# A change to a kernel

A Trainium2 kernel in raw Bass. Each change is traced through the code before it is run; then its result is given, and at the end why.

## The inputs

From the reference program:

~~~python
kernel_name = 'mk_adaln_attn_ffn_d1_seqx_r4_589c89'
~~~

The reference program's inputs, by name, type and shape:

~~~text
x: float32 [8, 512, 256]
fside_16xSxS_0: float32 [16, 512, 512]
cond_64: float32 [8, 64]
mask_BxS_bk0: bool [8, 512]
L0_cond_g_in: float32 [256]
L0_cond_null_attn_bias: float32 [16]
L0_cond_Wq: float32 [256, 1024]
L0_cond_Wkv: float32 [256, 128]
L0_cond_Wo: float32 [1024, 256]
L0_cond_g_out: float32 [256]
L0_attn_Wq: float32 [256, 256]
L0_attn_bq: float32 [256]
L0_attn_Wdown: float32 [256, 64]
L0_attn_bdown: float32 [64]
L0_attn_Wup: float32 [64, 512]
L0_attn_bup: float32 [512]
L0_attn_Wout: float32 [256, 256]
L0_attn_bout: float32 [256]
L0_cond2_wt: float32 [8, 256]
L0_cond2_wg: float32 [8, 64]
L0_cond2_w_gate: float32 [8, 256, 128]
L0_cond2_w_up: float32 [8, 256, 128]
L0_cond2_w_down: float32 [8, 128, 256]
L0_cond2_sw_gate: float32 [256, 256]
L0_cond2_sw_up: float32 [256, 256]
L0_cond2_sw_down: float32 [256, 256]
L0_ffn_in_proj_w: float32 [768, 256]
L0_ffn_in_proj_b: float32 [768]
L0_ffn_out_proj_w: float32 [256, 256]
L0_ffn_out_proj_b: float32 [256]
L0_ffn_ln1_g: float32 [256]
L0_ffn_ln1_b: float32 [256]
L0_ffn_ln2_g: float32 [256]
L0_ffn_ln2_b: float32 [256]
L0_ffn_w_group: float32 [256, 4]
L0_ffn_b_group: float32 [4]
L0_ffn_w_expert: float32 [4, 256, 2]
L0_ffn_b_expert: float32 [4, 2]
L0_ffn_w1: float32 [8, 256, 512]
L0_ffn_b1: float32 [8, 512]
L0_ffn_w2: float32 [8, 512, 256]
L0_ffn_b2: float32 [8, 256]
~~~

## The kernel

This version passes the check below. Parts that the changes do not touch are left out, as marked.

~~~python
from contextlib import ExitStack
import numpy as np
import concourse.bass as bass
from concourse import mybir
F32 = mybir.dt.float32
F32R = mybir.dt.float32r
I32 = mybir.dt.int32
U8 = mybir.dt.uint8
BF16 = mybir.dt.bfloat16
ALU = mybir.AluOpType
ACT = mybir.ActivationFunctionType
AX = mybir.AxisListType.X
P = 128
NB = 8
S = 512
NT = 4
D = 256
H = 16
DH = 64
NN = NB * NT
EPS = 1e-5
NEG = -1.0e30
CAUSAL = [0, 128, 384, 768, 1280]
VN = DH + H
HB = 32
LOTS = ([(0, 0), (0, 1), (1, 1)], [(kt, 2) for kt in range(3)], [(kt, 3) for kt in range(4)])
E8, M = 8, 128
NS_E = 2 * NN + E8
CAP = NN * P
F = 512
NS_H = NN + E8 - 1
ROW = D + 2
class Dry:
    def op(self, *a, **k):
        return self
# ... lines 36 to 38 left out
    def value_load(self, *a, **k):
        return 0
class Counts:
    def __init__(self, nc, ctx):
        self.nc, self.ctx = nc, ctx
        self.sem, self.value, self.real = {}, {}, False
        self.idle, self.over, self.count, self.landed = {True: [], False: []}, set(), {}, []
        self.born, self.part = {}, 0
    def begin(self, name):
        idle = self.idle[name[:2] == "i_"]
        self.sem[name] = idle.pop(0) if idle else self._new()
        self.value[name] = {}
        self.born[name] = self.part
    def _new(self):
        i = len(self.count)
        self.count[i] = 0
        return (i, self.ctx.enter_context(self.nc.semaphore(f"s{i}")))
    def did(self, name, *key):
        step = 16 if name[:2] in ("d_", "i_") else 1
        if not self.real:
            if name not in self.sem:
                self.begin(name)
            assert name not in self.over, name
            i = self.sem[name][0]
            self.count[i] += step
            assert key not in self.value[name], (name, key)
            self.value[name][key] = self.count[i]
        return self.sem[name][1], step
    def mark(self):
        self.landed.append([(name, *list(v)[-1]) for name, v in self.value.items() if name[:2] in ("d_", "i_")])
    def retire(self, last, kept=()):
        for name in list(self.sem):
            if name not in self.over and self.born[name] <= last and not name.startswith(kept):
                self.over.add(name)
                self.idle[name[:2] == "i_"].append(self.sem[name])
class Waits:
    def __init__(self, e, counts):
        self.e, self.c, self.seen = e, counts, {}
# ... lines 77 to 94 left out
    def __init__(self, ap, *over):
        self.ap, self.over = ap, list(over)
class Use:
    def __init__(self, i, cell):
        self.i, self.ap, self.room = i, cell.ap, cell.over
class Ring:
    def __init__(self, cells):
        self.cells = [c if isinstance(c, Cell) else Cell(c) for c in cells]
        self.n, self.taken = 0, {}
    def take(self, key, *over):
        if key not in self.taken:
            i = self.n % len(self.cells)
            self.n += 1
            self.taken[key] = Use(i, self.cells[i])
            self.cells[i].over = list(over)
        return self.taken[key]
    def of(self, key):
        return self.taken[key] if key in self.taken else Use(0, self.cells[0])
class Arena:
    def __init__(self, nc, start, end):
        self.nc, self.start, self.pos, self.end = nc, start, start, end
    def __call__(self, name, shape, dt=F32):
        size = int(np.prod(shape[1:])) * mybir.dt.size(dt)
        at = (self.pos + 31) // 32 * 32
        self.pos = at + size
        assert self.pos <= self.end, (name, self.pos, self.end)
        return self.nc.alloc_sbuf_tensor_at(name, list(shape), dt, offset=at)
class Spaces:
    def __init__(self, *arenas):
        self.arenas = arenas
    def __call__(self, name, shape, dt=F32):
        size = int(np.prod(shape[1:])) * mybir.dt.size(dt)
        for a in self.arenas:
            if (a.pos + 31) // 32 * 32 + size <= a.end:
                return a(name, shape, dt)
        raise AssertionError((name, size, [a.end - a.pos for a in self.arenas]))
def at(name, *key):
    return (name, *key)
def merge(*streams):
    done, out = [0] * len(streams), []
    total = max(n for _, n in streams)
    for k in range(1, total + 1):
        for i, (g, n) in enumerate(streams):
            while done[i] < n * k // total:
                done[i] += 1
                out += next(g, [])
    for g, _ in streams:
        for x in g:
            out += x
    return out
# ... lines 145 to 149 left out
        for i, (g, n) in enumerate(streams):
            while done[i] < n * k // total:
                done[i] += 1
                out += next(g, [])
        yield out
    rest = [x for g, _ in streams for part in g for x in part]
    if rest:
        yield rest
def cols(t):
    return t[tuple(slice(None) for _ in t.shape)]
def heads(ap, d=16):
    return ap.rearrange("p (h d) -> p h d", d=d)
SEG = [0, 130, 386, 772]
TURNED = [384 * t for t in range(NT)]
ALL = [(0, 129), (129, 386), (386, 771), (771, 1284)]
def nulls(rows):
    return rows.rearrange("p j (a b) -> p j a b", a=2)[:, :, :, 128:130]
def turned(ap, kt):
    if kt == NT - 1:
        return ap[:, TURNED[kt] + kt * P:TURNED[kt] + NT * P]
    return ap[:, 0:NT * 384].rearrange("p (t c) -> p t c", c=384)[:, kt:NT, kt * P:(kt + 1) * P]
def of_pair(ap, p):
    return ap[:, :, 2 * p:2 * p + 2].rearrange("p (a b) j -> p j a b", a=2)
def pre_steps(b):
    yield [("ln_x", b)]
    yield [("norm_x", b)]
    yield [("turn_x", b, 0)]
    yield [("turn_x", b, 1)]
    yield [("keys", b)]
    yield [("vals", b)]
def head_front(b, t):
    yield [("q2", b, t)]
    yield [("kv2", b, t)]
def head_middle(b, t):
    for u in range(4):
        yield [("hs", b, t, u)]
    yield [("hs_soft", b, t)]
    yield [("hs_sum", b, t)]
    for u in range(4):
        yield [("hv", b, t, u)]
    yield [("hv_end", b, t)]
def head_back(b, t):
    yield [("turn_o", b, t)]
    yield []
    yield [("x1", b, t)]
def head_steps(b):
    yield [("turn_h", b, 0)]
    yield [("turn_h", b, 1)]
    yield [("lat", b)]
    for i in range(NT + 3):
        parts = []
        if i >= 3:
            parts.append((head_back(b, i - 3), 3))
        if i < NT:
            parts.append((head_front(b, i), 2))
        if 1 <= i <= NT:
            parts.append((head_middle(b, i - 1), 11))
        yield from weave(*parts)
def last_heads():
    b = NB - 1
    start = [[("turn_h", b, 0)], [("turn_h", b, 1)], [("lat", b)]]
    start += [x for t in range(2) for x in head_front(b, t)]
    one = list(weave((head_middle(b, 0), 11), (head_middle(b, 1), 11), (head_front(b, 2), 2))) + list(head_front(b, 3))
    two = list(weave((head_middle(b, 2), 11), (head_middle(b, 3), 11), (head_back(b, 0), 3), (head_back(b, 1), 3)))
    return start, one, two, list(weave((head_back(b, 2), 3), (head_back(b, 3), 3)))
CLEARS = 32
FOLD_AT = 4
HROWS = 6
def order_one():
    out = [("ln_x", 0), ("norm_x", 0), ("fold_key",), ("turn_x", 0, 0), ("turn_x", 0, 1), ("keys", 0), ("vals", 0),
           ("queries", 0, 0), ("rest",)]
    half = H // 2
    last = NB * half
    def step(m):
        new, old, done = m < last, 1 <= m <= last, 2 <= m <= last + 1
        n, o, d = [(x // half, x % half) for x in (m, m - 1, m - 2)]
        score = lambda t: [("score", *n, t)] if new else []
        soft = lambda t: [("soft", *n, t)] if new else []
        turn = lambda *lots: [("turn_p", o[0], 2 * o[1] + j, lot) for j, lot in lots] if old else []
        x = [("values", *d)] if done else []
        yield x + ([("causal", m)] if m < half else []) + score(0) + ([("divide", *d)] if done else [])
        yield turn((0, 0), (0, 1)) + ([("nulls", *n)] if new else []) + soft(0)
        yield ([("normal", *o)] if old else []) + ([("queries", (m + 1) // half, (m + 1) % half)] if m + 1 < last else [])
        yield score(1)
        yield turn((0, 2), (1, 0)) + soft(1) + ([("spread", *o)] if old else [])
        x = [("project", *d)] if done else []
        end = done and d[1] == half - 1
        yield x + ([("pn_turn", d[0])] if end else [])
        yield score(2)
        yield turn((1, 1), (1, 2)) + soft(2) + ([("null", d[0], 0)] if end else [])
        yield [("null", d[0], 1), ("norm_o", d[0], 0)] if end else []
        yield score(3) + ([("norm_o", d[0], 1)] if end else [])
        yield [("turn_r", *o)] if old else []
        yield soft(3)
    side, hd = [], None
    for m in range(last + 2):
        if m >= half and m - half < CLEARS:
            out.append(("clear", m - half))
        if m == FOLD_AT:
            out.append(("fold_value",))
        if m % half == 1 and m // half + 1 < NB:
            side.append([pre_steps(m // half + 1), 0.18, 0.0])
        if m >= half + 2 and (m - 2) % half == 0:
            if hd:
                out += [y for part in hd[0] for y in part]
            hd = [head_steps((m - 2) // half - 1), 0.6, 0.0]
            side.append(hd)
        for x in step(m):
            out += x
            for s in side:
                s[2] += s[1]
                while s[2] >= 1.0:
                    s[2] -= 1.0
                    out += next(s[0], [])
    out += [y for part in hd[0] for y in part]
    return out, [y for stage in last_heads() for part in stage for y in part]
def setup_one(k, nc, ins):
    k.split = (k.hi - 160000) // 32 * 32
    sb, top = Arena(nc, k.base, k.split), Arena(nc, k.split, k.hi)
    k.order1, k.tail1 = order_one()
    k.xin = sb("xin", [P, NT, D])
    k.gin = top("w_gin", [P, 2])
    k.wq = top("w_wq", [P, 2, 1024])
    k.wk = sb("w_wk", [P, 2, 2, DH])
    k.wvn = sb("w_wvn", [P, 2, VN])
    k.nk = sb("w_nk", [P, DH])
    k.nb = sb("w_nb", [P, NT, H])
    k.nv = sb("w_nv", [P, 1])
    k.mrow = Ring([sb(f"mrow{i}", [P, S], U8) for i in range(2)])
    k.mneg = Ring([sb(f"mneg{i}", [P, S], BF16) for i in range(2)])
    k.mone1 = sb("mone1", [P, P], BF16)
    k.bias = top("bias", [P, H, 1280])
    k.wo = top("w_wo", [P, 8, D])
    k.gout = top("w_gout", [P, 2])
    k.awq = sb("w_awq", [P, 2, D])
    k.bq = sb("w_bq", [P, D])
    k.wd = sb("w_wd", [P, 2, DH])
    k.bd = sb("w_bd", [DH, 1])
    k.wup = sb("w_wup", [DH + 1, 512])
    k.wout = sb("w_wout", [P, 2, D])
    k.bout = sb("w_bout", [P, D])
    k.tmpA = sb("prod", [P, 3072])
    k.nvwo = sb("nvwo", [2 * HB, D])
    k.xnT = Ring([top(f"xnT{i}", [P, 2, S]) for i in range(2)])
    k.qT = Ring([top(f"qT{i}", [P, S]) for i in range(2)])
    k.oTT = Ring([top(f"oTT{i}", [P, S]) for i in range(2)])
    k.kz = Ring([top(f"kz{i}", [P, S]) for i in range(2)])
    k.vt = Ring([top(f"vt{i}", [P, NT, DH]) for i in range(2)])
    k.snl = Ring([sb(f"snl{i}", [P, NT, H]) for i in range(2)])
    k.pb = Ring([top(f"pb{i}", [P, 2, 1284]) for i in range(2)])
    k.ptb = Ring([top(f"ptb{i}", [P, 1664]) for i in range(2)])
    k.mst = Ring([sb(f"mst{i}", [P, 2, 2, NT]) for i in range(4)])
    k.rcb = Ring([sb(f"rcb{i}", [P, H, NT]) for i in range(2)])
    k.rcw = Ring([top("rcw", [P, NT, P])])
    k.rsb = Ring([top("rsb", [P, S])])
    k.pnn = Ring([sb(f"pnn{i}", [P, 2, 2, HB]) for i in range(2)])
    k.pnT = sb("pnT", [2 * HB, 2 * P])
    k.hn = sb("hn", [P, NT, D])
    k.hT = sb("hT", [P, 2, S])
    k.latT = sb("latT", [DH + 1, S])
    k.qs = Ring([sb(f"qs{i}", [P, D]) for i in range(3)])
    k.kvs = Ring([sb(f"kvs{i}", [P, 2, D]) for i in range(3)])
    k.sc = Ring([sb(f"sc{i}", [P, D]) for i in range(2)])
    k.sm = Ring([sb(f"sm{i}", [P, 3, H]) for i in range(2)])
    obs = [sb(f"ob{i}", [P, D]) for i in range(2)]
    k.obs = obs
    k.ob = Ring(obs)
    k.ob.cells[0].over = [at("nvwo_mm", 0)]
    k.zt = top("zt", [P, D])
    k.oT = Ring([sb(f"oT{i}", [P, 2, P]) for i in range(2)])
    k.xr = Ring([sb(f"xr{i}", [P, D]) for i in range(2)])
    k.prod = Ring([k.tmpA[:, i * 1024:(i + 1) * 1024] for i in range(3)])
    for cell in k.prod.cells:
        cell.over = [at("wn1", 0), at("wn1", 1)]
    for step, *key in k.order1 + k.tail1:
        if step in ("hs", "hv"):
            k.prod.take((step, *key), at(step + "_r", *key))
    k.lnx = ln_tiles(sb, "lnx", 1)
    k.early_exp = top("early_exp", [P, NT])
    k.nmr, k.minus = sb("nmr", [P, NT]), sb("minus", [P, NT])
    k.lno = ln_tiles(sb, "lno", 2)
    k.nvb = obs[0][:, :].rearrange("p (c h) -> p c h", c=8)
    k.rS = Ring([k.ps[:, i, :] for i in (0, 1, 2, 3)])
    k.rM = Ring([k.ps[:, i, :] for i in (4, 7)])
    k.acc = [k.ps[:, i, :] for i in (5, 6)]
def ln_tiles(sb, tag, n):
    return [dict(st=sb(f"{tag}st{i}", [P, NT, 6]), mv=sb(f"{tag}mv{i}", [P, NT, 2]),
                 ve=sb(f"{tag}ve{i}", [P, NT]), rs=sb(f"{tag}rs{i}", [P, NT])) for i in range(n)]
def sync_one(k, sp, w):
    ins, did = k.ins, k.c.did
    xv = ins["x"].rearrange("b (t p) d -> b p t d", p=P)
    wkv = ins["cond_wkv"].rearrange("(c p) n -> p c n", p=P)
    def once(name, dst, src):
        sp.dma_start(dst, src).then_inc(*did("d_" + name, 0))
    once("ident", cols(k.ident), ins["c_ident"])
    sp.dma_start(cols(k.xin), xv[0]).then_inc(*did("d_xin", 0))
    once("gin", cols(k.gin), ins["g_in"])
    once("nk", cols(k.nk), ins["cond"][0:1, :].broadcast_to([P, DH]))
    for j in range(2):
        sp.dma_start(k.wk[:, :, j, :], wkv[:, :, 0:DH]).then_inc(*did("d_wk", j))
    once("wv", k.wvn[:, :, 0:DH], wkv[:, :, DH:2 * DH])
    once("wq", cols(k.wq), ins["cond_wq"].rearrange("(c p) n -> p c n", p=P))
    once("nb", cols(k.nb), ins["null_bias"].rearrange("(o n h) -> o n h", o=1, n=1).broadcast_to([P, NT, H]))
    sync_one_steps(k, sp, w, k.order1)
def sync_rest(k, sp):
    ins, did = k.ins, k.c.did
    nvc = ins["cond"][1:2, :].rearrange("a d -> d a")
    def once(name, dst, src):
        sp.dma_start(dst, src).then_inc(*did("d_" + name, 0))
    load_bias(k, sp, 1)
    once("wo", cols(k.wo), ins["cond_wo"].rearrange("(c p) n -> p c n", p=P))
    load_bias(k, sp, 2)
    for j in range(2):
        sp.dma_start(k.nv[DH * j:DH * j + DH, :], nvc).then_inc(*did("d_nv", j))
    for g in range(3, 8):
        load_bias(k, sp, g)
    once("gout", cols(k.gout), ins["g_out"])
    once("awq", cols(k.awq), ins["attn_wq"].rearrange("(c p) n -> p c n", p=P))
    once("bq", cols(k.bq), row(ins["attn_bq"]))
    once("wd", cols(k.wd), ins["attn_wdown"].rearrange("(c p) n -> p c n", p=P))
    once("bdn", cols(k.bd), ins["attn_bdown"].rearrange("(n o) -> n o", o=1))
    sp.dma_start(k.wup[0:DH, :], ins["attn_wup"]).then_inc(*did("d_wup", 0))
    sp.dma_start(k.wup[DH:DH + 1, :], ins["attn_bup"].rearrange("(o n) -> o n", o=1)).then_inc(*did("d_wup", 1))
    once("wout", cols(k.wout), ins["attn_wout"].rearrange("(c p) n -> p c n", p=P))
    once("bout", cols(k.bout), row(ins["attn_bout"]))
def sync_one_steps(k, sp, w, order):
    ins, did = k.ins, k.c.did
    xv = ins["x"].rearrange("b (t p) d -> b p t d", p=P)
    for step, *key in order:
        if step == "keys":
            b = key[0]
            m8 = k.mrow.of(b)
# ... lines 382 to 395 left out
        elif step == "x_last":
            for t in range(NT):
                sp.dma_start(x1_tile(k, NB - 1, t), ins["x"][NB - 1, t * P:(t + 1) * P, :]).then_inc(*did("d_xl", t))
        elif step == "turn_o" and key[0] < NB - 1:
            b, t = key
            x = k.xr.of((b, t))
# ... lines 402 to 407 left out
def tensor_one(k, pe, w, order):
    did, ident = k.c.did, k.ident
    for step, *key in order:
# ... lines 411 to 444 left out
        elif step == "queries":
# ... lines 446 to 452 left out
            k.qT.take((b, p), at("S", b, p, NT - 1, 1))
        elif step == "score":
            b, p, t = key
            n = P * (t + 1)
# ... lines 457 to 494 left out
        elif step == "project":
            b, p = key
            o = k.oTT.of((b, p))
            w.wait_ge(at("oc", b, p), at("d_wo", 0))
            if p == 0 and b:
                w.wait_ge([at("norm_o", b - 1, t) for t in range(NT)])
            for t in range(NT):
                i = pe.matmul(k.acc[t // 2][:, t % 2 * D:(t % 2 + 1) * D], o.ap[:, t * P:(t + 1) * P], k.wo[:, p, :],
                              start=(p == 0 and t % 2 == 0), stop=False, skip_group_check=True)
            i.then_inc(*did("wo", b, p))
        elif step == "pn_turn":
# ... lines 506 to 511 left out
            i.then_inc(*did("pnT_t", b))
        elif step == "null" and key[1] == 0:
            b = key[0]
            w.wait_ge(at("pnT", b), at("nvwo", 0))
# ... lines 516 to 543 left out
        elif step == "kv2":
# ... lines 545 to 547 left out
            pe.matmul(m.ap, k.latT[:, t * P:(t + 1) * P], k.wup[:, :], start=True, stop=True).then_inc(*did("kv2", b, t))
        elif step == "turn_o":
            b, t = key
            m = k.rM.take(("turn_o", b, t), at("oT", b, t))
            o = k.ob.of((b, t))
            w.wait_ge(at("hv_n", b, t), m.room)
# ... lines 554 to 556 left out
        elif step == "x1":
# ... lines 558 to 563 left out
            i.then_inc(*did("wout", b, t))
def vector_one(k, dv, w, order):
    did = k.c.did
    rM, rS = k.rM, k.rS
    for step, *key in order:
# ... lines 569 to 598 left out
        elif step == "vals":
# ... lines 600 to 606 left out
            dv.scalar_tensor_tensor(sn.ap[:, :, :], m3[:, :, DH:VN], -1.0, k.nb[:, :, :], ALU.mult, ALU.subtract).then_inc(*did("snl", b))
        elif step == "score":
            b, p, t = key
            n = P * (t + 1)
# ... lines 611 to 655 left out
        elif step == "q2":
            b, t = key
            q = k.qs.take((b, t), [product_done("hs", b, t, u) for u in range(4)])
            w.wait_ge(at("q2", b, t), at("d_bq", 0), q.room)
            dv.tensor_tensor(q.ap[:, :], rM.of(("q2", b, t)).ap[:, 0:D], k.bq[:, :], ALU.add).then_inc(*did("q2b", b, t))
        elif step in ("hs", "hv"):
            b, t, u = key
            if u:
                product_sum(k, dv, w, step, b, t, u - 1)
            if on_dve(step, b, u):
                product(k, dv, w, step, b, t, u)
        elif step == "hs_soft":
            b, t = key
            product_sum(k, dv, w, "hs", b, t, 3)
            s, sm = k.sc.of((b, t)), k.sm.take((b, t), at("hv_n", b, t))
            s3 = heads(s.ap[:, :])
# ... lines 672 to 674 left out
            dv.tensor_tensor(s3, s3, sm.ap[:, 0, :].unsqueeze(2).broadcast_to([P, H, H]), ALU.subtract).then_inc(*did("hs_d", b, t))
        elif step == "hs_sum":
            b, t = key
            s, sm = k.sc.of((b, t)), k.sm.of((b, t))
# ... lines 679 to 681 left out
            dv.reciprocal(sm.ap[:, 2, :], sm.ap[:, 1, :]).then_inc(*did("hs_c", b, t))
        elif step == "hv_end":
            b, t = key
            product_sum(k, dv, w, "hv", b, t, 3)
            o3, sm = heads(k.ob.of((b, t)).ap[:, :]), k.sm.of((b, t))
            w.wait_ge(at("hv_r", b, t, 3), at("hs_c", b, t))
# ... lines 688 to 693 left out
def ln_stats(k, dv, w, tag, key, n, srcs):
    did = k.c.did
    for i, s in enumerate(srcs):
        dv.bn_stats(n["st"][:, i, :], s).then_inc(*did(tag + "_st", *key, i))
    for i in range(len(srcs)):
        w.wait_ge(at(tag + "_st", *key, i))
        dv.bn_aggr(n["mv"][:, i, :], n["st"][:, i, :]).then_inc(*did(tag + "_ag", *key, i))
    w.wait_ge(at(tag + "_ag", *key, len(srcs) - 1))
    dv.tensor_scalar(n["ve"][:, 0:len(srcs)], n["mv"][:, 0:len(srcs), 1], EPS, None, ALU.add).then_inc(*did(tag + "_ve", *key))
def x1_tile(k, b, t):
    return k.ex1[:, b * NT + t, :] if b == NB - 1 else k.xr.of((b, t)).ap[:, :]
def on_dve(step, b, u):
    return b == NB - 1 and u % 2 == (0 if step == "hs" else 1)
def product_done(step, b, t, u):
    return at(step + ("_mv" if on_dve(step, b, u) else "_mg"), b, t, u)
def product(k, e, w, step, b, t, u):
    pv = k.prod.of((step, b, t, u))
    if step == "hs":
        q3, k3 = heads(k.qs.of((b, t)).ap[:, :]), heads(k.kvs.of((b, t)).ap[:, 0, :])
        out = pv.ap.rearrange("p (h g d) -> p h g d", h=4, g=H)
# ... lines 714 to 721 left out
def product_sum(k, dv, w, step, b, t, u):
    pv = k.prod.of((step, b, t, u))
    if step == "hs":
        dst = k.sc.take((b, t), at("hs_s", b, t), [product_done("hv", b, t, i) for i in range(4)])
        src = pv.ap.rearrange("p (h g d) -> p h g d", h=4, g=H)
    else:
        dst = k.ob.take((b, t), at("oT_t", b, t))
        src = pv.ap.rearrange("p (h d g) -> p h d g", h=4, g=H)
    w.wait_ge(product_done(step, b, t, u), dst.room)
    dv.tensor_reduce(heads(dst.ap[:, :])[:, 4 * u:4 * u + 4, :], src, AX, ALU.add).then_inc(*k.c.did(step + "_r", b, t, u))
def load_bias(k, e, g):
    fv = k.ins["fside"].rearrange("h (t p) k -> t p h k", p=P)
    for t in range(NT):
        e.dma_start(k.bias[:, 2 * g:2 * g + 2, CAUSAL[t]:CAUSAL[t + 1]],
                    fv[t][:, 2 * g:2 * g + 2, 0:P * (t + 1)]).then_inc(*k.c.did(f"d_bias{g}", t))
def scalar_one(k, ac, w, order):
    did = k.c.did
    rM, rS = k.rM, k.rS
    for step, *key in order:
# ... lines 741 to 820 left out
        elif step == "kv2":
            b, t = key
            kv = k.kvs.take((b, t), [product_done(x, b, t, i) for x in ("hs", "hv") for i in range(4)])
            m4 = rM.of(("kv2", b, t)).ap.rearrange("p (g i d) -> p g i d", g=H, i=2)
            w.wait_ge(at("kv2", b, t), kv.room)
            ac.activation(heads(kv.ap[:, 0, :]), m4[:, :, 0, :], ACT.Copy).then_inc(*did("kv2c", b, t, 0))
            ac.activation(kv.ap[:, 1, :].rearrange("p (d g) -> p g d", g=H), m4[:, :, 1, :], ACT.Copy).then_inc(*did("kv2c", b, t, 1))
        elif step == "hs_soft":
            b, t = key
            s = k.sc.of((b, t))
            w.wait_ge(at("hs_d", b, t))
            ac.activation(s.ap[:, :], s.ap[:, :], ACT.Exp, scale=0.25).then_inc(*did("hs_e", b, t))
        elif step == "turn_o":
            b, t = key
            ot = k.oT.take((b, t), at("wout", b, t))
            w.wait_ge(at("oT_t", b, t), ot.room)
            ac.activation(ot.ap[:, :, :], rM.of(("turn_o", b, t)).ap[:, 0:D].rearrange("p (c k) -> p c k", c=2),
                          ACT.Copy).then_inc(*did("oT", b, t))
def gpsimd_one(k, po, w, order):
    did = k.c.did
    for step, *key in order:
# ... lines 842 to 856 left out
        elif step == "null":
            n = k.lno[key[1]]
            w.wait_ge(at("lno_ve", *key), at("mhalf", 0))
            po.tensor_tensor(n["rs"][:, 0:2], n["ve"][:, 0:2], k.mhalf[:, 0:2], ALU.pow).then_inc(*did("lno_rs", *key))
        elif step == "clear" and key[0] == 0:
            po.memset(k.zt[:, :], 0.0).then_inc(*did("zero", 0))
        elif step in ("hs", "hv"):
            b, t, u = key
            if not on_dve(step, b, u):
                product(k, po, w, step, b, t, u)
        elif step == "x_last":
            w.wait_ge(at("d_xl", NT - 1))
            for t in range(NT):
                x = x1_tile(k, NB - 1, t)
                po.tensor_tensor(x, x, k.bout[:, :], ALU.add).then_inc(*did("xb", NB - 1, t))
        elif step == "turn_o" and key[0] < NB - 1:
            b, t = key
            x = k.xr.take((b, t), at(f"d_x1_{t % 2}", b, t))
            w.wait_ge(at(f"d_xr{t % 2}", b, t), at("d_bout", 0))
            po.tensor_tensor(x.ap[:, :], x.ap[:, :], k.bout[:, :], ALU.add).then_inc(*did("xb", b, t))
GB = NB // 2
GT = GB * NT
LOT = ((0, 3 * NT), (3 * NT, NN - NT), (NN - NT, NN))
LAST = len(LOT) - 1
def lot(b):
    return [g for g, (n0, n1) in enumerate(LOT) if n0 <= b * NT < n1][0]
def routes(g):
    return [("r_lgc", g), ("r_soft", g), ("r_rank", g), ("r_cnt", g), ("r_oh", g), ("count", g)]
SENT = (1, 1, 2, 1, 2, 2, 1, 2, 0, 2, 1)
def order_tail():
    start, one, two, end = last_heads()
    turns = [("r_init",)] + [(x, b) for b in range(NB - 1) for x in ("r_turn", "r_score", "r_back")]
    rows = [[("scatter", n) for n in range(*lots)] for lots in LOT]
# ... lines 890 to 893 left out
    for n, part in enumerate(one):
# ... lines 895 to 901 left out
    for n, part in enumerate(two):
        out += part + chain[:1]
        chain = chain[1:]
        if n % 4 != 3:
            out.append(next(share))
        out += early[:SENT[n]]
        early = early[SENT[n]:]
    out += chain
    for part in end:
# ... lines 911 to 916 left out
def order_two(share):
    out = [("mha_load",)] + share + [("expert", j) for j in range(4)] + [(x, g) for x in ("gate", "places") for g in range(len(LOT))]
    return out + [x for j in range(4, NS_E // 2 + 3) for x in
                  ([("expert", j)] + ([("keep", j // 3 - 2)] if j % 3 == 0 and 0 <= j // 3 - 2 < NB else []))]
def setup_two(k, nc, ins):
    sb, low = Arena(nc, k.split, k.hi), Arena(nc, k.base + 17 * 1024, k.split)
    k.tail, share = order_tail()
    k.exc, k.inc = [None] * len(LOT), [None] * len(LOT)
    k.order2 = order_two(share)
    k.yd = nc.dram_tensor("y_scratch", [NN, P, D], F32).ap()
    k.yed = nc.dram_tensor("ye_scratch", [NS_E * P, D], F32).ap()
# ... lines 928 to 930 left out
    k.before = sb("ew_before", [P, E8, E8])
# ... lines 932 to 986 left out
def pairs_of(j):
    return slice(2 * j * P, 2 * (j + 1) * P)
def route_ring(k, b):
    return k.rR if b < NB - 1 else k.rM
def sync_two(k, sp, w, order):
    did, ins = k.c.did, k.ins
    def load(name, i, dst, src):
        sp.dma_start(dst, src).then_inc(*did("d_" + name, i))
    for step, *key in order:
# ... lines 996 to 1029 left out
        elif step == "shared":
            i = key[0]
            if i >= 3 and i % 2 == 1:
                b = (i - 3) // 2
                w.wait_ge(at("sh_y", b, 1))
# ... lines 1035 to 1045 left out
def tensor_two(k, pe, w, order):
    did, ident = k.c.did, k.ident
    for step, *key in order:
# ... lines 1049 to 1060 left out
        elif step == "r_score":
            b = key[0]
            m = route_ring(k, b).take(("score", b), at("e_lgT", b))
            w.wait_ge(at("e_xT", b, 1), at("d_router", 3), m.room)
            for c in range(2):
# ... lines 1066 to 1087 left out
        elif step == "shared":
            i = key[0]
            if i < 2 * NB:
# ... lines 1091 to 1097 left out
                x.then_inc(*did("sh_mm", i))
            if i >= 3 and i % 2 == 1:
                b = (i - 3) // 2
                for v in range(2):
# ... lines 1102 to 1222 left out
def wide8(t, n):
    return t.unsqueeze(1).broadcast_to([P, n, E8])
# ... lines 1225 to 1312 left out
def route(k, dv, w, step, g):
    did = k.c.did
    n0, n1 = LOT[g]
    GT = n1 - n0
# ... lines 1317 to 1351 left out
def scalar_two(k, ac, w, order):
    did = k.c.did
    for step, *key in order:
# ... lines 1355 to 1362 left out
        elif step == "r_score":
            b = key[0]
            l = k.lgT.take(b, at("e_lgb", b))
            w.wait_ge(at("e_lg", b), at("e_csc", 0), l.room)
            ac.activation(l.ap[:, :], route_ring(k, b).of(("score", b)).ap[0:E8, :], ACT.Identity, bias=k.cs[:, b:b + 1], scale=0.5).then_inc(*did("e_lgT", b))
        elif step == "r_soft":
            g = key[0]
# ... lines 1370 to 1372 left out
        elif step == "shared":
            i = key[0]
            if i < 2 * NB:
                l = k.lk.take(i, at("sh_ml", i))
                w.wait_ge(at("sh_mm", i), l.room)
                ac.activation(l.ap[:, 0, :], k.rG.of(("sh", i)).ap, ACT.Copy, scale=0.01).then_inc(*did("sh_lk", i))
            if i >= 3 and i % 2 == 1:
                b = (i - 3) // 2
                y = k.yb.take(b, at(f"d_yd{b % 2}", b))
# ... lines 1382 to 1413 left out
            def fetch(n):
                x = k.exs.of(n)
                w.wait_ge(at("gix", 0), at("i_sc", NN - 1, 1), x.room)
                for u in range(2):
                    po.indirect_dma_start(x.ap[:, u, :], None, k.xed,
                                          bass.IndirectOffsetOnAxis(ap=k.gix[:, 2 * n + u:2 * n + u + 1], axis=0)).then_inc(*did(f"i_exs{n % 4}", n, u))
# ... lines 1420 to 1425 left out
SLOTS = 8 * G4
LEAD = 12
def fetch_steps(b):
    return {2: [("p_x", b), ("p_gather", b, 0)], 4: [("p_gather", b, 1)], 7: [("p_blend", b, 0), ("p_gather", b, 2)],
            13: [("p_blend", b, 1), ("p_gather", b, 3)], 21: [("p_blend", b, 2)], 25: [("p_blend", b, 3)], 26: [("p_keep", b)]}
TURN, QK, VAL = (-1, 1), ((6, 8), (12, 14), (20, 22), (28, 30)), (16, 18, 24, 26)
FT, FO = (7, 15, 17, 23), (10, 32, 34, 36)
FT_LAST, FO_LAST = (7, 9, 15, 17), (16, 18, 22, 26)
FIRST = SLOTS - LEAD
def spread(b, steps):
    return [[x for at_, part in steps if at_ == SLOTS * b + s for x in part] for s in range(SLOTS)]
def prepared(b):
    steps = [(SLOTS * (b - 1) + TURN[c], [("p_turn", b, c)]) for c in range(2)]
    steps += [(SLOTS * (b - 1) + QK[g][i], [("p_qk", b, g, i)]) for g in range(G4) for i in range(2)]
    return steps + [(SLOTS * (b - 1) + VAL[t], [("p_v", b, t)]) for t in range(NT)]
def finished(b):
    ft, fo = (FT_LAST, FO_LAST) if b == NB - 2 else (FT, FO)
    steps = [(SLOTS * (b + 1) + ft[t], [("f_load", b, t), ("f_bias", b, t), ("f_turn", b, t)]) for t in range(NT)]
    steps += [(SLOTS * (b + 1) + fo[t], [("f_out", b, t)]) for t in range(NT)]
    return steps + [(SLOTS * (b + 1) + fo[t] + 1, [("f_norm", b, t)]) for t in range(NT)]
def period(b):
# ... lines 1447 to 1456 left out
    for s in range(SLOTS):
        g, t, half = s // 8, s % 8 // 2, s % 2
        n = SLOTS * b + s
        i = n + LEAD
        if 0 <= b < NB and i < SLOTS * NB:
            out[s].append(("m_st", b, g, t, 1 - half))
        elif b == NB - 1 and half == 0:
            out[s] += [("m_st", b, g, t, 1), ("m_st", b, g, t, 0)]
        if 0 <= i < SLOTS * NB:
            out[s].append(("m_max",) + score(i))
        v = n - 3
        if v >= 0 and v % 2 == 0 and v // 32 < NB:
            out[s].append(("m_av", v // 32, v % 32 // 8, v % 8 // 2))
            if v % 8 == 6:
                out[s].append(("m_of", v // 32, v % 32 // 8))
        if s % 8 == 3 and 0 <= n - 11 < 32 * NB:
            out[s].append(("m_back", (n - 11) // 32, (n - 11) % 32 // 8))
        if s % 8 == 4 and 0 <= n + 4 < 32 * NB:
            out[s].append(("m_split", (n + 4) // 32, (n + 4) % 32 // 8))
        if s % 8 == 5 and 0 <= n + 3 < 32 * NB:
            out[s].append(("m_neg", (n + 3) // 32, (n + 3) % 32 // 8))
        out[s] += more[s]
    load = [x for e in range(E8) for x in (("g_w1", e), ("g_w2", e))] + [("g_b1",)]
    for i, x in enumerate(load):
        if i // 4 == b - 1:
            out[4 + 8 * (i % 4)].append(x)
    if b == NB - 2:
        out[30].append(("h_tables",))
    if b == NB - 1:
        out[3].append(("h_load", 0))
        out[17].append(("h_load", 1))
        for i in range(HLOT[0][1] // NT):
            for j, x in enumerate(("h_turn", "h_score", "h_back")):
                out[6 + 3 * i + j].append((x, i))
        out[25].append(("h_gate", 0))
        out[27].append(("h_count", 0))
    if b < 0:
        del out[:FIRST]
    if b == NB:
        del out[4:]
        out[2].append(("h_turn", NB - 2))
        out.append(last_rows(iter([("h_scatter", n) for n in range(*HLOT[0])])))
    return [x for part in out for x in part]
def score(i):
    return i // SLOTS, i % SLOTS // 8, i % 8 // 2, i % 2
def place(b, g, t, half):
    return SLOTS * b + 8 * g + 2 * t + half
def last_rows(lots):
    b = NB - 1
    some = lambda n: [next(lots) for _ in range(n)]
    out = [("h_score", b - 1)] + [("f_turn", b, t) for t in range(NT)] + [("h_back", b - 1)]
    out += [("f_bias", b, 2)] + some(3) + [("f_bias", b, 3)] + some(6) + [("f_out", b, 0)] + some(1)
    out += [("f_out", b, 1), ("h_gate", 1), ("f_norm", b, 0)] + some(1)
    out += [("f_out", b, 2), ("f_norm", b, 1)] + some(1) + [("f_out", b, 3), ("f_norm", b, 2), ("f_norm", b, 3)]
    return out + [("h_turn", b), ("h_count", 1)] + list(lots) + [("h_scatter", n) for n in range(*HLOT[1])]
def order_three():
    out = [("m_init",)] + [x for part in fetch_steps(0).values() for x in part]
    out += [("m_fill",), ("p_turn", 0, 0), ("p_turn", 0, 1), ("p_x", 1)]
    out += [("p_qk", 0, 0, 0), ("p_qk", 0, 0, 1), ("p_gather", 1, 0), ("p_qk", 0, 1, 0), ("p_qk", 0, 1, 1), ("p_gather", 1, 1)]
    out += [("p_v", 0, 0), ("p_v", 0, 1), ("m_banks",)] + period(-1)
    for b in range(NB + 1):
        out += period(b)
    out += [("h_score", NB - 1), ("h_back", NB - 1), ("h_gate", HLAST), ("h_count", HLAST)]
    return out + [("h_scatter", n) for n in range(*HLOT[HLAST])] + [("h_slots",)]
# ... lines 1521 to 1577 left out
def tile_norm(k, t):
    n = k.lnm[0]
    return dict(st=n["st"][:, t:t + 1, :], mv=n["mv"][:, t:t + 1, :], ve=n["ve"][:, t:t + 1], rs=n["rs"][:, t:t + 1])
def band(ap, j):
    return ap[32 * j:32 * j + 32]
def sync_three(k, sp, w, order):
    did, ins = k.c.did, k.ins
    for step, *key in order:
        if step == "p_x":
            b = key[0]
            if b:
                w.wait_ge(at("m_tr", b - 1, 1), at("d_myd", b - 1), at(f"d_yd{b % 2}", b))
                sp.dma_start(cols(k.mx), k.yd[b * NT:(b + 1) * NT].rearrange("t p d -> p t d")).then_inc(*did("d_mx", b))
        elif step == "p_qk" and key[2]:
            b, g, _ = key
            qa, qb, kb = k.qa.of((b, g)), k.qb.of((b, g)), k.kb.of((b, g))
# ... lines 1594 to 1606 left out
        elif step == "f_load":
# ... lines 1608 to 1610 left out
            sp.dma_start(z.ap[:, :], k.yd[b * NT + t]).then_inc(*did(f"d_mz{t}", b, t))
        elif step == "f_norm" and key[0] < NB - 2:
            b, t = key
            w.wait_ge(at("m_lb", b, t))
# ... lines 1615 to 1623 left out
def tensor_three(k, pe, w, order):
    did, ident = k.c.did, k.ident
    for step, *key in order:
# ... lines 1627 to 1658 left out
        elif step == "m_st":
            b, g, kt, half = key
            i = place(b, g, kt, 1 - half) + LEAD
            if i < SLOTS * NB:
                scores(k, pe, w, [score(i)], [(b, g, kt, half)])
            elif half:
                if len(k.qE.cells) == 1:
                    k.qE.cells.append(Cell(k.ps[:, 2:4, :], [at("m_max", b, G4 - 1, NT - 1, j) for j in range(2)]))
                scores(k, pe, w, [], [(b, g, kt, 1), (b, g, kt, 0)])
        elif step == "m_banks":
# ... lines 1669 to 1732 left out
def bits(use):
    return use.ap[:, :].bitcast(F32)
def one_bank(ap):
    return ap[:, 0, :] if len(ap.shape) == 3 else ap
def prep_ring(k, what, b, i):
    return k.qP if b == 0 and (what == "turn" or i < 2) else k.qM
def scored(b, g):
    return [at("m_ST", b, g, NT - 1, i) for i in (1, 0)]
def score_ring(k, b, g, t, half):
    return k.qS if place(b, g, t, half) < SLOTS * (NB - 1) + LEAD else k.qL
def rows_ring(k, b):
    return k.qM if b < NB - 1 else k.qF
# ... lines 1745 to 1845 left out
def gpsimd_three(k, po, w, order):
    did = k.c.did
    for step, *key in order:
        if step == "p_gather":
# ... lines 1850 to 1852 left out
            for u in range(2):
# ... lines 1854 to 1856 left out
                po.indirect_dma_start(y.ap[:, :], None, k.yed, bass.IndirectOffsetOnAxis(ap=k.epos[:, n:n + 1], axis=0)).then_inc(*did(f"i_mg{y.i}", b, t, u))
        elif step == "p_qk" and key[2]:
            b, g, _ = key
            z, qa = k.zq.of((b, g)), k.qa.of((b, g))
# ... lines 1861 to 1880 left out
        elif step == "f_out":
# ... lines 1882 to 1884 left out
            po.tensor_tensor(n["rs"][:, 0:1], n["ve"][:, 0:1], k.mhalf[:, 0:1], ALU.pow).then_inc(*did("lnm_rs", b, t))
        elif step == "f_norm" and key[0] < NB - 1:
            b, t = key
            z = k.zb[t].of((b, t))
# ... lines 1889 to 1895 left out
HLOT = ((0, NN - 2 * NT), (NN - 2 * NT, NN - NT), (NN - NT, NN))
HLAST = len(HLOT) - 1
HX, HZ, HG = 10, 6, 4
def hlot(b):
    return max(0, b - (NB - 3))
def count_ring(k, g):
    return k.hX if g == 1 else k.hA
def order_four():
    return [("h_more",)] + [("h_expert", j) for j in range(NS_H + 5)] + [("h_end",)]
def setup_four(k, nc, ins):
# ... lines 1906 to 1938 left out
    k.lnh = ln_tiles(sb, "h_ln", 3)
    free = score(SLOTS * (NB - 1) + LEAD - 2)
    bank = [Cell(k.ps[:, i, :], at("m_max", *free) if i < 2 else None) for i in range(8)]
    for i in (2, 3):
# ... lines 1943 to 1948 left out
    def load(name, i, dst, src):
        sp.dma_start(dst, src).then_inc(*did("d_" + name, i))
# ... lines 1951 to 1974 left out
def tensor_four(k, pe, w, order):
    did, ident = k.c.did, k.ident
    for step, *key in order:
# ... lines 1978 to 1985 left out
        elif step == "h_score":
            b = key[0]
            m, xt = k.hA.take(("score", b), at("h_lgT", b)), k.hxT.of(b)
            w.wait_ge(at("h_xT", b, 1), at("d_gx", 8), at("d_bg", 0), at("d_bx", 0), m.room)
            for c in range(2):
# ... lines 1991 to 2230 left out
def scalar_four(k, ac, w, order):
    did, ins = k.c.did, k.ins
    for step, *key in order:
# ... lines 2234 to 2238 left out
                w.wait_ge(at("h_tr", b, c), xt.room)
                ac.activation(xt.ap[c][:, :], k.hA.of(("turn", b, c)).ap, ACT.Copy).then_inc(*did("h_xT", b, c))
        elif step == "h_score":
            b = key[0]
            l = k.hlgT.take(b, at("h_lgb", b))
            w.wait_ge(at("h_lg", b), at("d_myd", NB - 1), at("m_tr", NB - 1, 1), l.room)
            ac.activation(l.ap[:, :], k.hA.of(("score", b)).ap[0:12, :], ACT.Identity, bias=k.bgx[:, 0:1]).then_inc(*did("h_lgT", b))
        elif step == "h_gate":
            g = key[0]
            l = k.hlg[:, HLOT[g][0]:HLOT[g][1], :]
            w.wait_ge(at("hg_sub", g))
            ac.activation(l, l, ACT.Exp).then_inc(*did("hg_exp", g))
        elif step == "h_expert":
            j = key[0]
            if j < NS_H:
                t = k.hsT.take(j, at("h_h", j))
                w.wait_ge(at("h_sT_t", j), t.room)
                ac.activation(t.ap[:, :, :], k.hX.of(("e", j)).ap[:, 0:D].rearrange("p (c k) -> p c k", c=2), ACT.Copy).then_inc(*did("h_sT", j))
            if 0 <= j - 2 < NS_H:
                n = j - 2
                t = k.hhT.take(n, at("h_o", n))
                w.wait_ge(at("h_hT_t", n), t.room)
                ac.activation(t.ap[:, :, :], k.hT4.of(("e", n)).ap.rearrange("p (f k) -> p f k", f=4), ACT.Relu).then_inc(*did("h_relu", n))
def gpsimd_four(k, po, w, order):
    did = k.c.did
    for step, *key in order:
        if step == "h_scatter":
            n = key[0]
            w.wait_ge(at("h_gs", n // NT), at("h_id", n // NT), at("hc_pos", hlot(n // NT)))
            po.indirect_dma_start(k.xhd, bass.IndirectOffsetOnAxis(ap=k.hsposi[:, n:n + 1], axis=0), k.x2b[n // NT][:, n % NT, :],
                                  None).then_inc(*did("i_hsc", n))
        elif step == "h_expert":
            j = key[0]
            def fetch(n):
                x = k.hxs.of(n)
                w.wait_ge(at("hgix", 0), at("i_hsc", NN - 1), x.room)
                po.indirect_dma_start(x.ap[:, :], None, k.xhd, bass.IndirectOffsetOnAxis(ap=k.hgix[:, n:n + 1], axis=0)).then_inc(*did(f"i_hxs{n % HX}", n))
            if j == 0:
                for n in range(3):
                    fetch(n)
            if 0 <= j - 5 < NS_H:
                n = j - 5
                w.wait_ge(at("h_res", n), at(f"i_out{(n - 1) % HZ}", n - 1) if n else None)
                po.indirect_dma_start(k.out.rearrange("b s d -> (b s) d"), bass.IndirectOffsetOnAxis(ap=k.hxs.of(n).ap[:, D + 1:D + 2].bitcast(I32), axis=0),
                                      k.hz.of(n).ap[:, :], None).then_inc(*did(f"i_out{n % HZ}", n))
            if j + 3 < NS_H:
                fetch(j + 3)
            if 0 <= j - 1 < NS_H:
                n = j - 1
                x, r = k.hxs.of(n), k.hxg.take(n, at("h_res", n))
                w.wait_ge(at(f"i_hxs{n % HX}", n), r.room)
                po.indirect_dma_start(r.ap[:, :], None, k.x1c.rearrange("t p d -> (t p) d"),
                                      bass.IndirectOffsetOnAxis(ap=x.ap[:, D + 1:D + 2].bitcast(I32), axis=0)).then_inc(*did(f"i_hxg{n % HG}", n))
            if 0 <= j - 3 < NS_H:
                n = j - 3
                i, l = n % 2, k.lnh[n // 2 % 3]
                w.wait_ge(at("h_ve", n), at("mhalf", 0))
                po.tensor_tensor(l["rs"][:, i:i + 1], l["ve"][:, i:i + 1], k.mhalf[:, 0:1], ALU.pow).then_inc(*did("h_rs", n))
ONE = frozenset("x_last turn_h lat q2 kv2 hs hs_soft hs_sum hv hv_end turn_o x1".split())
class Kernel:
    def __init__(self, nc, ctx, ins, out):
        self.nc, self.ins, self.out = nc, ins, out
        self.c = Counts(nc, ctx)
        self.fence = ctx.enter_context(nc.semaphore("fence"))
        self.ps = ctx.enter_context(nc.psum_tensor("ps", [P, 8, 512], F32))
        self.x1d = nc.dram_tensor("x1_scratch", [NN, P, D], F32).ap()
        self.x2d = nc.dram_tensor("x2_scratch", [NN, P, D], F32).ap()
        self.x1c = nc.dram_tensor("x1c_scratch", [NN, P, D], F32).ap()
        self.xhd = nc.dram_tensor("xh_scratch", [E8 * CAP, ROW], F32).ap()
        self.xed = nc.dram_tensor("xe_scratch", [E8 * CAP, D], F32).ap()
        self.lo, self.hi = nc.sbuf_base, nc.sbuf_usable_end
        sb = Arena(nc, self.lo, self.hi)
        self.ident = sb("ident", [P, P])
        self.mhalf = sb("mhalf", [P, NT])
        self.epos = sb("e_pos2", [P, 2 * NN], I32)
        self.egate = sb("e_gate2", [P, 2 * NN])
        self.base = sb.pos
        self.ereg, self.hreg, self.hreg_v = {}, {}, {}
        setup_one(self, nc, ins)
        setup_two(self, nc, ins)
        setup_three(self, nc, ins)
        setup_four(self, nc, ins)
def row(v):
    return v.rearrange("(o n) -> o n", o=1).broadcast_to([P, v.shape[0]])
def sync_program(k, sp, w, part):
    if part == 0:
        sync_one(k, sp, w)
    elif part == 1:
        for x in k.tail + k.order2:
            (sync_one_steps if x[0] in ONE else sync_two)(k, sp, w, [x])
    elif part == 2:
        for x in k.order3:
            (sync_four if x[0][:2] == "h_" else sync_three)(k, sp, w, [x])
    else:
        sync_four(k, sp, w, k.order4)
def tensor_program(k, pe, w, part):
    if part == 0:
        tensor_one(k, pe, w, k.order1)
    elif part == 1:
        for x in k.tail + k.order2:
            (tensor_one if x[0] in ONE else tensor_two)(k, pe, w, [x])
    elif part == 2:
        for x in k.order3:
            (tensor_four if x[0][:2] == "h_" else tensor_three)(k, pe, w, [x])
    else:
        tensor_four(k, pe, w, k.order4)
def vector_program(k, dv, w, part):
    if part == 0:
        dv.memset(k.mone1[:, :], 0.0).then_inc(*k.c.did("mone0", 0))
        w.wait_ge(at("mone0", 0))
        for j in range(2):
            dv.memset(k.mone1[DH * j:DH * j + 1, :], 1.0).then_inc(*k.c.did("mone1", j))
        dv.memset(k.latT[DH:DH + 1, :], 1.0).then_inc(*k.c.did("latones", 0))
        for i in range(2):
            dv.memset(k.pnn.cells[i].ap[:, :, :, :], 0.0).then_inc(*k.c.did("pn_pad", i))
        vector_one(k, dv, w, k.order1)
    elif part == 1:
        for x in k.tail + k.order2:
            (vector_one if x[0] in ONE else vector_two)(k, dv, w, [x])
    elif part == 2:
        for x in k.order3:
            (vector_four if x[0][:2] == "h_" else vector_three)(k, dv, w, [x])
    else:
        vector_four(k, dv, w, k.order4)
def scalar_program(k, ac, w, part):
    if part == 0:
        load_bias(k, ac, 0)
        w.wait_ge(at("mhalf", 0))
        ac.activation(k.early_exp[:, :], k.mhalf[:, :], ACT.Exp).then_inc(*k.c.did("early_exp", 0))
        scalar_one(k, ac, w, k.order1)
    elif part == 1:
        for x in k.tail + k.order2:
            (scalar_one if x[0] in ONE else scalar_two)(k, ac, w, [x])
    elif part == 2:
        for x in k.order3:
            (scalar_four if x[0][:2] == "h_" else scalar_three)(k, ac, w, [x])
    else:
        scalar_four(k, ac, w, k.order4)
def gpsimd_program(k, po, w, part):
    if part == 0:
        po.memset(k.mhalf[:, :], -0.5).then_inc(*k.c.did("mhalf", 0))
        po.memset(k.minus[:, :], -1.0).then_inc(*k.c.did("minus", 0))
        gpsimd_one(k, po, w, k.order1)
    elif part == 1:
        for x in k.tail + k.order2:
            (gpsimd_one if x[0] in ONE else gpsimd_two)(k, po, w, [x])
    elif part == 2:
        for x in k.order3:
            (gpsimd_four if x[0][:2] == "h_" else gpsimd_three)(k, po, w, [x])
    else:
        gpsimd_four(k, po, w, k.order4)
PARTS = 4
HEADS = ("hT", "lat", "q2", "kv2", "hs_", "hv_", "oT", "wout", "xb", "x1", "d_xr", "d_x1")
PROGRAMS = (tensor_program, vector_program, scalar_program, gpsimd_program, sync_program)
def meet(k, e, w, part, sync):
    if sync:
        w.wait_ge(*k.c.landed[part])
    e.drain().then_inc(k.fence, 1)
    e.wait_ge(k.fence, len(PROGRAMS) * (part + 1))
def build(nc, ins, out):
    with ExitStack() as ctx:
        k = Kernel(nc, ctx, ins, out)
        for part in range(PARTS):
            k.c.part = part
            for program in PROGRAMS:
                dry = Dry()
                program(k, dry, Waits(dry, k.c), part)
            k.c.mark()
            k.c.retire(part, HEADS if part == 0 else ())
        k.c.real = True
        block = ctx.enter_context(nc.Block())
        def run(program):
            def body(e):
                w = Waits(e, k.c)
                for part in range(PARTS):
                    program(k, e, w, part)
                    if part < PARTS - 1:
                        meet(k, e, w, part, program is sync_program)
            return body
        block.tensor(run(tensor_program))
        block.vector(run(vector_program))
        block.scalar(run(scalar_program))
        block.gpsimd(run(gpsimd_program))
        block.sync(run(sync_program))
def constants():
    before = np.tril(np.ones((8, 8), np.float32), -1)
    wide = lambda v: np.ascontiguousarray(np.broadcast_to(v.astype(np.float32), (P, v.size)))
    return {
        "c_upper": np.triu(np.ones((P, P), np.float32), 1),
        "c_thr": wide(np.arange(2 * NB * NT) * P),
        "c_iota": wide(np.arange(80)),
        "c_place": np.concatenate([wide(np.arange(E8) * CAP), np.arange(P, dtype=np.float32)[:, None]], 1),
        "c_ident": np.eye(P, dtype=np.float32),
        "c_before": np.ascontiguousarray(np.broadcast_to(before, (P, 8, 8))),
    }
def side_by_side(q, key):
    both = np.stack([v.reshape(*v.shape[:-1], H, 16) for v in (q, key)], -2)
    return np.ascontiguousarray(both.reshape(*q.shape[:-1], 2 * D))
def layout(inputs):
    a = {k: np.ascontiguousarray(v) for k, v in inputs.items()}
    col = lambda v, n: np.ascontiguousarray(v.reshape(n, P).T)
    wi, bi = a["L0_ffn_in_proj_w"], a["L0_ffn_in_proj_b"]
    place = np.arange(P) % 32
    rows = np.stack([np.where(place < 16, 0.25, 1.0), (place == 0) * 1.0 - (place == 1)], 1).astype(np.float32)
    t = {
        "x": a["x"], "fside": a["fside_16xSxS_0"], "cond": a["cond_64"], "mask": a["mask_BxS_bk0"].view(np.int32),
        "g_in": col(a["L0_cond_g_in"], 2), "g_out": col(a["L0_cond_g_out"], 2),
        "null_bias": a["L0_cond_null_attn_bias"], "cond_wq": a["L0_cond_Wq"], "cond_wkv": a["L0_cond_Wkv"],
        "cond_wo": a["L0_cond_Wo"],
        "attn_wq": a["L0_attn_Wq"], "attn_bq": a["L0_attn_bq"], "attn_wdown": a["L0_attn_Wdown"],
        "attn_bdown": a["L0_attn_bdown"], "attn_wup": a["L0_attn_Wup"], "attn_bup": a["L0_attn_bup"],
        "attn_wout": a["L0_attn_Wout"], "attn_bout": a["L0_attn_bout"],
        "condT": np.ascontiguousarray(a["cond_64"].T),
        "moe_wt": np.ascontiguousarray(a["L0_cond2_wt"].T), "moe_wg": np.ascontiguousarray(a["L0_cond2_wg"].T),
        "moe_gate": a["L0_cond2_w_gate"], "moe_up": a["L0_cond2_w_up"], "moe_down": a["L0_cond2_w_down"],
        "sh_gate": a["L0_cond2_sw_gate"], "sh_up": a["L0_cond2_sw_up"], "sh_down": a["L0_cond2_sw_down"],
        "wi_qk": side_by_side(wi[0:D].T, wi[D:2 * D].T), "wi_v": np.ascontiguousarray(wi[2 * D:3 * D].T), "bi": bi,
        "bi_qk": np.ascontiguousarray(np.concatenate([side_by_side(bi[0:D], bi[D:2 * D]).reshape(NT, P).T, rows], 1)),
        "wo2": np.ascontiguousarray(a["L0_ffn_out_proj_w"].T), "bo2": a["L0_ffn_out_proj_b"],
        "ln1_g": a["L0_ffn_ln1_g"], "ln1_b": a["L0_ffn_ln1_b"], "ln2_g": a["L0_ffn_ln2_g"], "ln2_b": a["L0_ffn_ln2_b"],
        "w_group": a["L0_ffn_w_group"], "b_group": a["L0_ffn_b_group"],
        "w_expert": a["L0_ffn_w_expert"], "b_expert": a["L0_ffn_b_expert"].reshape(8),
        "w1": a["L0_ffn_w1"], "b1": a["L0_ffn_b1"], "w2": a["L0_ffn_w2"], "b2": a["L0_ffn_b2"],
    }
    t.update(constants())
    return t
def kernel(**inputs):
    import concourse.bacc as bacc
    from concourse.bass_utils import run_bass_kernel_spmd
    arrays = layout({k: np.asarray(v) for k, v in inputs.items()})
    nc = bacc.Bacc("TRN2", target_bir_lowering=False, num_devices=1, dynamic_dma_scratch_size=4096)
    ins = {k: nc.dram_tensor("in_" + k, v.shape, mybir.dt.from_np(v.dtype), kind="ExternalInput").ap()
           for k, v in arrays.items()}
    out = nc.dram_tensor("out_y", (NB, S, D), F32, kind="ExternalOutput").ap()
    build(nc, ins, out)
    r = run_bass_kernel_spmd(nc, [{"in_" + k: v for k, v in arrays.items()}], core_ids=[0])
    return r.results[0]["out_y"]
~~~

## The check

Each version is built for the chip and then run in the instruction-level simulator with its race detector on. The run must end, and the outputs must be finite and agree with the reference within bounds. A version can fail by a data race, a semaphore race, a deadlock, NaN or inf, wrong values, a read of memory that it has not written, or a refusal by the build. The simulator fills memory that was never written with NaN and refuses most reads of bytes that still belong to an earlier tile.

## Change 1, to the kernel above

~~~diff
--- before.py
+++ after.py
@@ -263,6 +263,17 @@
                     out += next(s[0], [])
     out += [y for part in hd[0] for y in part]
     return out, [y for stage in last_heads() for part in stage for y in part]
+MIDDLE = frozenset("hs hs_soft hs_sum hv hv_end".split())
+def behind_scores(order):
+    out, held = [], []
+    for x in order:
+        if x[0] in ("hs_soft", "hv_end") or held and x[0] in MIDDLE:
+            held.append(x)
+            continue
+        out.append(x)
+        if x[0] == "score":
+            out, held = out + held, []
+    return out + held
 def setup_one(k, nc, ins):
     k.split = (k.hi - 160000) // 32 * 32
     sb, top = Arena(nc, k.base, k.split), Arena(nc, k.split, k.hi)
@@ -2351,7 +2362,7 @@
         dv.memset(k.latT[DH:DH + 1, :], 1.0).then_inc(*k.c.did("latones", 0))
         for i in range(2):
             dv.memset(k.pnn.cells[i].ap[:, :, :, :], 0.0).then_inc(*k.c.did("pn_pad", i))
-        vector_one(k, dv, w, k.order1)
+        vector_one(k, dv, w, behind_scores(k.order1))
     elif part == 1:
         for x in k.tail + k.order2:
             (vector_one if x[0] in ONE else vector_two)(k, dv, w, [x])
~~~

### Trace

1. Hunks in order.
 - Hunk 1 adds `MIDDLE` and `behind_scores(order)`. It is a list filter: it starts holding at `hs_soft` or `hv_end`, keeps holding any `MIDDLE` step while something is held, and releases after the next `score`, or at the very end by `return out + held`. It touches no buffer or shape by itself.
 - Hunk 2 passes `behind_scores(k.order1)` to `vector_one` in part 0. The other four engines still take `k.order1`. Affected through Vector order: `prod`, `sc`, `sm`, `ob`, and semaphores `hs_r`, `hs_x`, `hs_d`, `hs_s`, `hs_c`, `hv_r`, `hv_n`.

2. Does the reorder upset semaphore values or ring slots? `build` runs the same `vector_program` dry and real, so `did` assigns counts in the new order in the dry run, and the real run issues in that same order. Held steps keep their relative order, so `sc.take`, `sm.take` and `ob.take` run in the same key sequence. `prod` cells are taken in `setup_one` from the unchanged `k.order1`. Room waits go by name and key. Numbering is consistent, and no assertion of `did` (`assert key not in self.value[name]`) is met twice, since every step still appears exactly once.

3. Are Vector's operands or engines changed? No instruction is added or altered; only positions move. Same-engine waits such as `w.wait_ge(at("hv_r", b, t, 3), at("hs_c", b, t))` still follow their producers, because the whole middle group stays in order.

4. How far can a step be moved in the steady state? `step(m)` yields twelve parts, with scores in parts 1, 4, 7 and 10. Each part is followed by side work, and `head_steps` advances at 0.6 per part, so about two head parts lie between scores. A head middle has eleven parts: `hs` x4, `hs_soft`, `hs_sum`, `hv` x4, `hv_end`. Weaving puts `q2` with `hs_sum`, and `x1`, `kv2` before `hv_end`.

5. Can a middle-of-run `x1` overtake its own `hv_end`? `head_back(b, t)` runs in iteration t+3, `head_middle(b, t)` in iteration t+1. For t=0, `hv_end` is at the end of iteration 1 and `x1` at the end of iteration 3, 22 head parts later. That is about 36 main parts, with many scores in between. For t=3, `hv_end` ends iteration 4, and `turn_o` of t=3 comes four head parts later, roughly seven main parts, which contain a score while `m < last`. So those middle trips do not show this cycle. Other engines' waits in this stretch (`scalar_one`, `gpsimd_one`, `wait_ge`) are partly left out and are not guessed at.

6. What happens where scores stop? `last = NB * half = 64`, and `score = lambda t: [("score", *n, t)] if new else []` with `new` being `m < 64`. The loop is `for m in range(last + 2)`, so m = 64 and m = 65 produce no score at all. Does a held step exist then?

7. Count the last head stream. `hd` is created when `(m - 2) % half == 0`, so the last is at m = 58, with b = (58-2)//8 - 1 = 6. Its parts: three initial ones (1 to 3); iteration 0, two parts (4, 5); iterations 1 to 4, eleven each (6-16, 17-27, 28-38, 39-49); iteration 5, three parts (50-52); iteration 6, three parts (53-55). The body of `weave` is partly left out, but its printed tail and the twin `merge` give this distribution.

8. Place the last score. From m = 58 to m = 63 there are 72 main parts. The last score is part 10 of m = 63, which is main part 70. Head parts emitted before it: floor(0.6 * 69) = 41. Part 42 follows main part 70, and part 43 follows main part 72. In iteration 4, part 39 is `hs` 0, part 42 is `hs` 3, and part 43 is `("hs_soft", 6, 3)`. So `hs_soft` for b=6, t=3 comes after the last score of the whole order. The margin is two main parts, beyond any rounding of the repeated 0.6.

9. Follow `behind_scores` from there. `hs_soft, 6, 3` is held. `hs_sum`, four `hv` and `hv_end` of (6, 3) are held behind it. No score remains, so they go out only by `return out + held`, after everything else in Vector's part 0. Ahead of them on Vector now stand `x1` of (6, 1) at part 49, (6, 2) at part 52 and (6, 3) at part 55, together with the m = 64 and 65 work.

10. Does Scalar proceed without the held step? Its order is unchanged. At `hs_soft` (6, 3) it issues `w.wait_ge(at("hs_d", b, t))`, and `hs_d` is incremented only by Vector's `dv.tensor_tensor(s3, s3, ...).then_inc(*did("hs_d", b, t))`, now at Vector's end. Scalar's queue stops there. Behind it stands `turn_o` (6, 2) at part 50, whose copy increments `oT`.

11. Does Vector reach its end? The projection `wout` of (6, 2) and (6, 3) comes from the PE `x1` step, which consumes `oT`, as shown by `k.oT.take((b, t), at("wout", b, t))`. Even with Scalar free, `turn_o` (6, 3) on the PE waits `at("hv_n", b, t)`, from Vector's held `hv_end` (6, 3). The Vector branch of `x1` lies in the left-out part of `vector_one`. The projection result is in PSUM, and the Trainium skill's PSUM page bars GPSIMD and DMA from it, so Vector or Scalar must read it. The printed end of `scalar_one` has no `x1` branch after `turn_o`; adding two tensors, PSUM plus `xr`, is Vector work.

12. The cycle: Vector at `x1` (6, 2) needs `wout` (6, 2); the PE needs `oT` (6, 2); Scalar sits at `hs_soft` (6, 3) needing `hs_d`; Vector would issue that only after `x1`. For (6, 3) the dependence runs directly through `hv_n` as well. GPSIMD adds another knot: `null` of b = 7 is behind the `hv` products of (6, 3) in its queue, and `norm_o` (7, ...) on Vector precedes the flush; the waits of `product` are left out, so this one remains secondary.

13. Could a race be met first? The moved sums still signal `hs_r` and `hv_r` after reading `prod`, and the product's cell carries that over list; the printed code shows no unordered access. An early stall elsewhere would have the same form as the finding.

14. Weighing: numbering, slots and operands hold. The tail at m = 64 and 65 has no score to release the held group, so Vector's flush stands behind steps that need it. That stall does not depend on timing. Forecast: a deadlock near the end of part 0.

Verdict before the run: it deadlocks (chance of passing: 4 in 100).

### Result

The version deadlocked.

~~~text
DeadlockException: Deadlock detected!
simulate(): machine quiescent with 12 timeline(s) still parked — deadlock:
  Core 0: DVE is stuck at I-18642 (EventSemaphore, just before kernel.py:704): s17 (Sem118) is 25 and must be >= 26. PL I-30159 (TensorTensor, kernel.py:2307) would add 1, but comes 821 instructions after I-28703, where PL is stuck; 46 more instructions would add to it.
  Core 0: PE is stuck at I-5784 (Matmult, kernel.py:487): s61 (Sem162) is 378 and must be >= 379. ACT I-25992 (Activation, kernel.py:815) would add 1, but comes 3 instructions after I-25988, where ACT is stuck; 14 more instructions would add to it.
  Core 0: PL is stuck at I-28703 (EventSemaphore, just before kernel.py:732): s68 (Sem169) is 27 and must be >= 28. ACT I-25988 (Activation, kernel.py:843) would add 1, but ACT is stuck at it; 7 more instructions would add to it.
  Core 0: ACT is stuck at I-25988 (Activation, kernel.py:843): s46 (Sem147) is 27 and must be >= 28. DVE I-18692 (TensorTensor, kernel.py:686) would add 1, but comes 31 instructions after I-18642, where DVE is stuck; 260 more instructions would add to it.
  Core 0: SP is stuck at I-30981 (DMACopy, kernel.py:418): s51 (Sem152) is 25 and must be >= 26. DVE I-18
~~~

## Trying a fix

Step 9 found it. ACT at kernel.py:843 waits for the 28th `hs_d`, key (6, 3), from the held DVE line 686, 31 instructions past DVE's stop. That stop, s17 at 25 below 26, is likely `x1` (6, 1). The SP line is cut.

~~~diff
--- before.py
+++ after.py
@@ -267,6 +267,7 @@
 def behind_scores(order):
     out, held = [], []
+    left = sum(x[0] == "score" for x in order)
     for x in order:
-        if x[0] in ("hs_soft", "hv_end") or held and x[0] in MIDDLE:
+        if left and (x[0] in ("hs_soft", "hv_end") or held and x[0] in MIDDLE):
             held.append(x)
             continue
@@ -274,4 +275,5 @@
         if x[0] == "score":
             out, held = out + held, []
+            left -= 1
     return out + held
 def setup_one(k, nc, ins):
~~~

After the last score `left` is 0, so `hs_soft` (6, 3) and its followers keep their places in `k.order1`, ahead of `x1` (6, 1). Holding before that score is unchanged, and the failing run had already passed those trips. Each step still appears once, so dry and real counts agree, and no space is added. The remaining risk is a race or a later stall in the rest of the run that the deadlock hid. Chance of passing: 92 in 100.

The patched version passed the check.

The run confirms that the stall is gone and that no race or second fault stood behind it; the patched version was not run on a chip. The patch cures the fault. `left` stops new holding once the last score has released what was held. It gives up only the delay of the middle of (6, 3) from `hs_soft` on, which had no score to stand behind. That Vector stopped in `x1` (6, 1) was a guess at a left-out branch. Not all of the followers stand ahead of `x1` (6, 1): both it and `hv_end` (6, 3) are in part 49, and by the weaving of step 4 `x1` comes first. It does not need that `hv_end`, and `hs_soft` (6, 3) is ahead of it.

## Why change 1 failed

Rule, from the code and the message: each engine issues in order, so a wait whose increment stands behind another engine's wait that itself depends on the first wait never ends. Before the change the order common to all engines protected these lines. The waits themselves are unsatisfiable, which the Trainium skill's page on debugging hangs lists as a cause, so a chip would hang too (not run).

The trace in hindsight. The forecast was right. Steps 7 to 10 decided it: the count of 55 head parts, part 43 after the last score, and Scalar's `hs_d` wait.

False: step 12, "Vector at `x1` (6, 2) needs `wout` (6, 2); the PE needs `oT` (6, 2)". Vector stopped for a 26th value, which is key (6, 1), and SP's stall at 26 fits that too. `turn_o` (6, 1) is in part 42, ahead of the Exp on Scalar, and PE was held up by a later Scalar instruction. Step 11 likewise passed over (6, 1). The `x1` branch was inferred from left-out lines.

Step 8's "Part 42 follows main part 70" is one early: the repeated 0.6 stays just under 1.0 there, so part 42 follows main part 71; part 43 still follows main part 72.

To carry over. When one engine's step list is reordered in a kernel whose engines walk one common list, find the steps that now come later and the steps that they now stand behind. Where a trigger releases held steps, look also at what comes after the last trigger. Then check which other engine's wait needs those steps before the reordered engine gets there.
